# A change to a kernel

A Trainium2 kernel in Tile for eight cores. Each change is traced through the code before it is run; then its result is given, and at the end why.

## The kernel

This version passes the check below. Parts that the changes do not touch are left out, as marked.

~~~python
import ml_dtypes
import numpy as np
import concourse.bass as bass
from concourse import mybir
AF = mybir.ActivationFunctionType
OP = mybir.AluOpType
AX = mybir.AxisListType
F32 = mybir.dt.float32
BF = mybir.dt.bfloat16
FP16 = mybir.dt.float16
I32 = mybir.dt.int32
F32R = mybir.dt.float32r
NPBF = ml_dtypes.bfloat16
N = 3327
T = 26
R = 416
NT = T * 128
HID = 341
GROUPS = [list(range(8))]
QT = [(0, 128), (128, 128), (256, 128), (384, 32)]
HC = [(0, 128), (128, 128), (256, 85)]
# ... lines 22 to 27 stand in the diff
def _tables():
    inv = 1.0 / 10000.0 ** (np.arange(0, 32, 2, dtype=np.float32) / 32)
    fr = np.outer(np.arange(NT, dtype=np.float32), inv)
    emb = np.concatenate([fr, fr], axis=-1)
    cos, sin = np.cos(emb).astype(np.float32), np.sin(emb).astype(np.float32)
# ... lines 33 to 54 left out
class _Blob:
    def __init__(self):
        self.parts, self.off, self.n = [], {}, 0
    def add(self, name, arr):
# ... lines 59 to 63 left out
        self.parts.append(full)
# ... lines 65 to 134 left out
def kernel(tc, ins, outs):
    nc = tc.nc
    out = outs[0]
    V, S, G, TE = nc.vector, nc.scalar, nc.gpsimd, nc.tensor
# ... lines 139 to 143 left out
    sb_cm = tc.tile_pool(name="sb", bufs=1)
    wk_cm = tc.tile_pool(name="wk", bufs=1)
    sb = sb_cm.__enter__()
    wk = wk_cm.__enter__()
    sbp = sb
    pa_cm = tc.tile_pool(name="pa", bufs=1)
    pa = pa_cm.__enter__()
# ... lines 151 to 163 left out
    An = pa1.tile([128, 4, NT], BF, name="An")
# ... lines 165 to 171 left out
    ga = sb.tile([128, 3, 2], BF, name="ga")
    nc.gpsimd.dma_start(ga[:], ins["L0_gnn_gat_a"][:, :, :].rearrange("k (s o) u -> o k (s u)", s=2))
    nc.gpsimd.dma_start(xb[0:127, T - 1, :], ins["x"][3200:N, :])
    adj = ins["adj"]
# ... lines 176 to 189 left out
    wgru, bgru = {}, {}
# ... lines 191 to 200 left out
    lnw = sb.tile([128, 2], BF, name="lnw")
# ... lines 202 to 224 left out
    idb, cenb, bidt, selqt, selut, selkt = (vb[n] for n in ("idb", "cen", "bid", "selq", "selu", "selk"))
    idl = vb["idb2"]
    selet, onesb, s12t = vb["sele"], vb["onesb"], vb["s12"]
    sel96t, nbt, idf = (vf[n] for n in ("sel96", "nb", "idf"))
# ... lines 229 to 231 left out
    AT = pa.tile([128, 432 * T], BF, name="AT")
    MT = pa.tile([128, 432 * T], BF, name="MT")
    ATv = AT[:, : T * R].rearrange("p (t r) -> p t r", r=R)
    MTv = MT[:, : T * R].rearrange("p (t r) -> p t r", r=R)
    ATd = AT[:].rearrange("p (t q) -> p t q", q=432)[:, :, :16]
    MTd = MT[:].rearrange("p (t q) -> p t q", q=432)[:, :, :16]
    hT = sb.tile([128, R], F32, name="hT")
    hThl = sb.tile([128, 2, R], BF, name="hThl")
# ... lines 240 to 243 left out
    uhl = pa.tile([128, T, 35], FP16, name="uhl")
    V.memset(uhl[:], 0.0)
    def split(hl, src, eng_hi):
        if eng_hi is S:
            S.copy(hl[:, 0, :], src)
        else:
            eng_hi.tensor_copy(hl[:, 0, :], src)
        V.tensor_tensor(hl[:, 1, :], src, hl[:, 0, :], OP.subtract)
    ps_cm = tc.tile_pool(name="ps1", bufs=6, space=bass.MemoryType.PSUM)
    ps = ps_cm.__enter__()
    def bank(dt=F32, n=512):
        return ps.tile([128, n], dt, name="b", tag="b")
    bu = ps.tile([128, 512], F32, name="bu", tag="bu", bufs=1)
    be = ps.tile([128, 512], F32, name="be", tag="be", bufs=1)
    st = pa.tile([128, T, 6], F32, name="st")
    mv = pa.tile([128, T, 2], F32, name="mv")
    rs = sb.tile([128, T], F32, name="rs")
    xTa = pa1.tile([128, T, 128], BF, name="xTa")
    def xgroup(t0, t1):
        b = bank(BF, 1024)
        for t in range(t0, t1):
            TE.transpose(b[:, (t - t0) * 128 : (t - t0) * 128 + 128], xb[:, t, :], idb)
        S.copy(xTa[:, t0:t1, :].rearrange("p a b -> p (a b)"), b[:, : (t1 - t0) * 128])
        for t in range(t0, t1):
# ... lines 268 to 275 stand in the diff
    b0 = bank(BF, 1024)
    for k in range(3):
# ... lines 278 to 301 stand in the diff
        eng.tensor_scalar(hn[:, t, :], xb[:, t, :], mv[:, t, 0:1], rs[:, t : t + 1], OP.subtract, OP.mult)
    def hweight(t, eng):
        b = bank()
        TE.matmul(b[:, :384], lhsT=xTa[:, t, :], rhs=rw16[:], start=True, stop=True)
        if eng is S:
            S.activation(hW[:, t, :], b[:, :384], AF.Copy, scale=rs[:, t : t + 1])
        else:
            V.tensor_scalar(hW[:, t, :], b[:, :384], rs[:, t : t + 1], None, OP.mult)
    def ablock(qt):
        r0, rn = QT[qt]
        step = 1024 // rn
        for t0 in range(0, T, step):
            n = min(step, T - t0)
            b = bank(BF, 1024)
            for j in range(n):
                TE.transpose(
                    b[:, j * rn : j * rn + rn], An[:rn, qt, (t0 + j) * 128 : (t0 + j) * 128 + 128], idb[:rn, :rn]
                )
            bv_ = b[:, : n * rn].rearrange("p (t r) -> p t r", r=rn)
            if n < 8:
# ... lines 322 to 328 stand in the diff
        )
    def eblock(qt):
        r0, rn = QT[qt]
        for t in range(T):
            TE.matmul(
                be[:35, r0 : r0 + rn],
                lhsT=uhl[:, t, :],
                rhs=MTv[:, t, r0 : r0 + rn],
# ... lines 337 to 348 stand in the diff
    V.tensor_tensor(mv[:, :, 1], st[:, :, 2], st[:, :, 5], OP.add)
    V.tensor_tensor(dmu[:], dmu[:], dmu[:], OP.mult)
    V.tensor_scalar(mv[:, :, 1], mv[:, :, 1], 1.0 / 128, None, OP.mult)
    V.scalar_tensor_tensor(mv[:, :, 1], dmu[:], 0.25, mv[:, :, 1], OP.mult, OP.add)
    V.tensor_scalar(mv[:, :, 0], mv[:, :, 0], 0.5, None, OP.mult)
    ugroup(0, 26)
# ... lines 355 to 392 stand in the diff
    dmb = dmt.unsqueeze(1).to_broadcast([128, T, 16])
    EG = pa.tile([6, 8, R + 4], FP16, name="EG")
    with tc.collective(replica_groups=GROUPS, shared_outs=[EG[:]], sems=1) as cc:
        (recv,) = cc.sems
        inc = cc.remote_dma_broadcast_einops(EG[0:3], eh[:], remote_sem=recv, repeat="R p f -> S p R f")
        inc += cc.remote_dma_broadcast_einops(EG[3:6], el[:], remote_sem=recv, repeat="R p f -> S p R f")
        cc.wait_inc(recv, inc, acquire=[EG[:]])
    hweight(0, S)
    hweight(1, V)
    S.copy(xTb[:], xTa[:, :, bass.ds(pid * 16, 16)])
    xTbf = xTb[:].rearrange("p a b -> p (a b)")
    bc_ = bank()
    TE.matmul(bc_[:, :R], lhsT=cenb, rhs=xTbf, start=True, stop=True)
    hs = pa.tile([128, R], F32, name="hs")
    S.square(hs[:], bc_[:, :R])
    hweight(2, S)
    hweight(3, V)
    bvx = bank()
    TE.matmul(bvx[:, :R], lhsT=oneso.bitcast(F32R), rhs=hs[:].bitcast(F32R), start=True, stop=True)
    S.activation(hs[:], bvx[:, :R], AF.Ln, bias=eps5[:])
    S.activation(hs[:], hs[:], AF.Exp, scale=-0.5)
    V.tensor_tensor(dgz[:], ATd, dmb, OP.mult)
# ... lines 415 to 422 stand in the diff
    V.tensor_tensor(lw[:, 1:2], lw[:, 1:2], lw[:, 0:1], OP.subtract)
    V.tensor_scalar(lw[:, 1:2], lw[:, 1:2], 1.0 / 31, None, OP.mult)
    bc = bank()
    TE.matmul(bc[:96, 0:2], lhsT=sel96t, rhs=lw[:], start=True, stop=True)
    lw96 = sb.tile([96, 2], F32, name="lw96")
    V.tensor_copy(lw96[:], bc[:96, 0:2])
    negc = sb.tile([96, 1], F32, name="negc")
    V.scalar_tensor_tensor(negc[:], lw96[:, 1:2], nbt, lw96[:, 0:1], OP.mult, OP.subtract)
    EGv = EG[:, :, :R].rearrange("k r (t q) -> k t r q", q=16)
    GA = An[:96, 0, :]
    GT = An[:, 1, : T * 96].rearrange("p (t b) -> p t b", b=96)
    chunks = [(j0, min(512, NT - j0)) for j0 in range(0, NT, 512)]
    def gchunk(j0, n):
        b = bank()
        TE.matmul(b[:96, :n], lhsT=s12t, rhs=EGv[:, j0 // 128 : (j0 + n) // 128], start=True, stop=True)
        ge = pa.tile([96, 512], F32, name="ge", bufs=3)
        V.tensor_scalar(ge[:, :n], b[:96, :n], negc[:], LNCAP, OP.add, OP.min)
        S.activation(GA[:, j0 : j0 + n], ge[:, :n], AF.Exp)
    def gtrans(j0, n):
        t0, m = j0 // 128, n // 128
# ... lines 443 to 467 stand in the diff
    TE.matmul(bo[:96, :R], lhsT=bidt, rhs=ind[:], start=True, stop=True)
    sm = pa.tile([96, R], F32, name="sm")
    V.tensor_scalar(sm[:], bs[:96, :R], 1e-30, None, OP.max)
    pw = pa.tile([96, R], I32, name="pw")
    V.tensor_scalar(pw[:], sm[:].bitcast(I32), 0x7F800000, None, OP.bitwise_and)
    V.tensor_scalar(pw[:], pw[:], -1, 0x7F000000, OP.mult, OP.add)
    oh = pa.tile([96, R], BF, name="oh")
    V.tensor_tensor(oh[:], bo[:96, :R], pw[:].bitcast(F32), OP.mult)
    on1 = pa.tile([96, R], BF, name="on1")
    S.copy(on1[:], bo[:96, :R])
    ohf = pa.tile([96, R], F32, name="ohf")
    V.tensor_tensor(ohf[:], sm[:], pw[:].bitcast(F32), OP.mult)
    S.activation(ohf[:], ohf[:], AF.Ln, scale=3.0)
    S.activation(ohf[:], ohf[:], AF.Exp, scale=-1.0)
    G.tensor_tensor(ohf[:], ohf[:], on1[:], OP.mult)
    ohl = pa.tile([96, 2, R], BF, name="ohl")
# ... lines 484 to 494 stand in the diff
    wT = {}
    for key, t in wgru.items():
        b = bank(BF, 1024)
        for g in range(3):
            TE.transpose(b[:, g * 128 : g * 128 + 128], t[:, g, :], idb)
# ... lines 500 to 517 stand in the diff
    hnf = hn[:].rearrange("p a b -> p (a b)")
    W3 = 3 * R
    def three(ap):
        return ap.rearrange("p (k r) -> p k r", k=3)
    PAb = [three(An[:, 3, i * W3 : i * W3 + W3].bitcast(FP16)) for i in range(2)] + [three(hnf[:, :W3])]
    pcb = [three(xbf[:, i * W3 : i * W3 + W3]) for i in range(2)] + [three(hnf[:, W3 : 2 * W3].bitcast(BF))]
    def mm_hl(dst, w, hl, start, stop):
        TE.matmul(dst, lhsT=w, rhs=hl[:, 0, :], start=start, stop=False)
        TE.matmul(dst, lhsT=w, rhs=hl[:, 1, :], start=False, stop=stop)
    p2_cm = tc.tile_pool(name="ps2", bufs=2, space=bass.MemoryType.PSUM)
    p2 = p2_cm.__enter__()
    es = [p2.tile([128, 512], F32, name=f"es{k}", tag=f"es{k}", bufs=1) for k in range(3)]
    def mbank():
        return p2.tile([128, 512], F32, name="m", tag="m", bufs=1)
# ... lines 532 to 537 left out
    def scale(k):
        b = mbank()
        TE.matmul(b[:, :R], lhsT=selst[:, k, :], rhs=ohl[:, 0, :], start=True, stop=False)
        TE.matmul(b[:, :R], lhsT=selst[:, k, :], rhs=ohl[:, 1, :], start=False, stop=True)
        S.copy(esc[:, k, :], b[:, :R])
    def diag_row():
        b = mbank()
        TE.matmul(b[:, :R], lhsT=onesb, rhs=dg[:].rearrange("p a b -> p (a b)"), start=True, stop=True)
        S.copy(dbc[:], b[:, :R])
    bg = {4: diag_row, 7: lambda: scale(0), 9: lambda: scale(1), 11: lambda: scale(2)}
    ewi, ewh, eb = wT["edge", "ih"], wT["edge", "hh"], gb["edge"]
    def e_hn():
        b = mbank()
        mm_hl(b[:, :R], ewh[:, 256:384], hThl, True, True)
        S.activation(ghb[:], b[:, :R], AF.Identity, scale=0.5, bias=eb[:, 3:4])
    def e_gate(i, dst):
        b = mbank()
        mm_hl(b[:, :R], ewh[:, 128 * i : 128 * i + 128], hThl, True, False)
        mm_hl(b[:, :R], ewi[:, 128 * i : 128 * i + 128], nshl, False, True)
        S.activation(dst[:], b[:, :R], AF.Tanh, scale=0.5, bias=eb[:, i : i + 1])
    def e_n():
        V.scalar_tensor_tensor(ghb[:], gtr[:], 1.0, ghb[:], OP.add, OP.mult)
        b = mbank()
        mm_hl(b[:, :R], ewi[:, 256:384], nshl, True, True)
        V.tensor_tensor(ghb[:], b[:, :R], ghb[:], OP.add)
    bg[13] = e_hn
    bg[15] = lambda: e_gate(0, gtr)
    bg[17] = lambda: e_gate(1, gtz)
    bg[19] = e_n
    bg[20] = lambda: S.activation(gnn[:], ghb[:], AF.Tanh, bias=eb[:, 2:3])
# ... lines 568 to 573 stand in the diff
        at = ATv[:, t, :]
        for k in range(3):
            P = p2.tile([128, 512], F32, name="P", tag="P", bufs=4)
            TE.matmul(
                P[:, :R],
# ... lines 579 to 583 left out
            if k == 2 and t % 8:
                V.tensor_tensor(PA[:, k, :], P[:, :R], at, OP.mult)
            else:
                S.copy(pc[:, k, :], P[:, :R])
                (G if k == 0 else V).tensor_tensor(PA[:, k, :], pc[:, k, :], at, OP.mult)
        PAs[t] = PA
    def gather_es(t):
        for k in (2, 1, 0):
            TE.matmul(
                es[k][:, :R],
                lhsT=hW[:, t, k * 128 : k * 128 + 128],
                rhs=PAs[t][:, k, :],
                start=t == 0,
                stop=t == T - 1,
            )
    products(0)
    products(1)
    for t in range(2, T):
# ... lines 602 to 610 stand in the diff
        V.tensor_tensor(esc[:, k, :], es[k][:, :R], esc[:, k, :], OP.mult)
    V.tensor_tensor(esT[:], esc[:, 0, :], esc[:, 1, :], OP.add)
    V.tensor_tensor(esT[:], esT[:], esc[:, 2, :], OP.add)
    split(eshl, esT[:], S)
    G.tensor_tensor(gnn[:], gnn[:], dbc[:], OP.mult)
    G.tensor_tensor(ed[:], gnn[:], xT[:], OP.add)
    G.tensor_scalar(dh[:], dbc[:], 0.5, None, OP.mult)
# ... lines 618 to 621 left out
    sb2_cm = tc.tile_pool(name="sb2", bufs=1)
    wk2_cm = tc.tile_pool(name="wk2", bufs=1)
    sb = sb2_cm.__enter__()
    wk = wk2_cm.__enter__()
    ps_cm = tc.tile_pool(name="ps3", bufs=8, space=bass.MemoryType.PSUM)
# ... lines 627 to 629 left out
    nhb, ntr, ntz, nnn = (wk.tile([128, R], F32, name=n) for n in ("nhb", "ntr", "ntz", "nnn"))
    wi, wh, bb = wT["node", "ih"], wT["node", "hh"], gb["node"]
    pr, pz, pn, pi = bank3(), bank3(), bank3(), bank3()
    mm_hl(pn[:, :R], wh[:, 256:384], hThl, True, True)
    mm_hl(pr[:, :R], wh[:, 0:128], hThl, True, False)
    mm_hl(pz[:, :R], wh[:, 128:256], hThl, True, False)
    wqT = sb.tile([128, 3, 128], BF, name="wqT")
    b = bank3(BF, 1024)
    for k in range(3):
        TE.transpose(b[:, k * 128 : k * 128 + 128], wqn[:, k, :], idl)
    TE.transpose(b[:, 384:392], rtn[:], idl[:8, :8])
    S.activation(nhb[:], pn[:, :R], AF.Identity, scale=0.5, bias=bb[:, 3:4])
# ... lines 642 to 644 left out
    S.activation(ntr[:], pr[:, :R], AF.Tanh, scale=0.5, bias=bb[:, 0:1])
    V.scalar_tensor_tensor(nhb[:], ntr[:], 1.0, nhb[:], OP.add, OP.mult)
    V.tensor_tensor(nhb[:], pi[:, :R], nhb[:], OP.add)
    S.activation(ntz[:], pz[:, :R], AF.Tanh, scale=0.5, bias=bb[:, 1:2])
    S.activation(nnn[:], nhb[:], AF.Tanh, bias=bb[:, 2:3])
# ... lines 650 to 652 left out
    V.tensor_tensor(ntr[:], hT[:], nnn[:], OP.subtract)
    G.tensor_tensor(tn[:], nnn[:], dbc[:], OP.mult)
# ... lines 655 to 661 left out
    w13T = {w: sb.tile([128, 8, 384], BF, name=w + "T") for w in ("w1", "w3")}
# ... lines 663 to 702 left out
    hh = sb.tile([128, R], F32, name="hh")
# ... lines 704 to 707 left out
    S.activation(r1[:], bv[:, :R], AF.Ln, bias=epst[:, 0:1])
    S.activation(r1[:], r1[:], AF.Exp, scale=-0.5)
# ... lines 710 to 712 left out
    for q, (r0, rn) in enumerate(QT):
        for i in range(2):
            TE.matmul(
                bvv[:rn, q * 64 : q * 64 + 64],
                lhsT=hhl[:, i, r0 : r0 + rn],
# ... lines 718 to 729 left out
    split(khl, k1[:], S)
    ksq = wk.tile([64, R], BF, name="ksq")
    S.square(ksq[:], k1[:])
    kst = sb.tile([97, 2, R + 2], BF, name="kst")
    G.memset(kst[0:96, :, R:], 0.0)
    G.memset(kst[96:97, :, :], 1.0)
    kn = sb.tile([97, 2, 1], F32, name="kn")
    for g in range(2):
# ... lines 738 to 740 left out
        S.copy(kst[0:96, g, :R], b[:96, :R])
        b = bank3()
        TE.matmul(b[:97, :R], lhsT=selut[0:64, g, :], rhs=ksq[:], start=True, stop=True)
        V.tensor_reduce(kn[96:97, g, :], b[96:97, :R], AX.X, OP.max)
    V.tensor_scalar(kst[96:97, :, R : R + 1], kn[96:97], 1.02, None, OP.mult)
    vs = sb.tile([128, 4, 2, 2, 32], BF, name="vs")
    for (pp, q0, q1) in ((128, 0, 3), (32, 3, 4)):
        src = bvv[:pp, q0 * 64 : q1 * 64].rearrange("p (q g d) -> p q g d", g=2, d=32)
        V.tensor_copy(vs[:pp, q0:q1, :, 0, :], src)
        V.tensor_tensor(vs[:pp, q0:q1, :, 1, :], src, vs[:pp, q0:q1, :, 0, :], OP.subtract)
    KR = sb.tile([97, 2, 8, R + 2], BF, name="KR")
# ... lines 752 to 763 stand in the diff
                inc += cc.remote_dma_broadcast_einops(
                    VG[:, q * 8 : q * 8 + rn // 16, g, 0:64],
                    vs[:rn, q, g, :, :].rearrange("p a b -> p (a b)"),
                    remote_sem=recv,
# ... lines 768 to 773 stand in the diff
    q1, q2 = ntr, ntz
    V.tensor_tensor(q1[:], bq[:, :R], cqt[:, 0, :], OP.mult)
    V.tensor_tensor(q2[:], bqr[:, :R], cqt[:, 1, :], OP.mult)
    V.tensor_tensor(q1[:], q1[:], q2[:], OP.add)
    qhl = sb.tile([128, 2, R], BF, name="qhl")
    split(qhl, q1[:], S)
# ... lines 780 to 782 left out
    for h in range(4):
# ... lines 784 to 786 left out
        S.copy(QS[0:96, h, :], b[:96, :R])
# ... lines 788 to 797 left out
    for h in range(4):
        b = bank3()
        TE.matmul(b[:97, :R], lhsT=selut[:, h, :], rhs=qsq[:], start=True, stop=True)
        bqn.append(b)
    V.tensor_reduce(kmx[96:97, :, 0], KR[96:97, :, :, R], AX.X, OP.max)
    V.tensor_scalar(kmx[96:97], kmx[96:97], -1.02 / 260, None, OP.mult)
    sev = sb.tile([97, 1], F32, name="sev")
    G.memset(sev[:], 7.0)
    for h in range(4):
        if h % 2:
            S.activation(QS[96:97, h, :], bqn[h][96:97, :R], AF.Identity, scale=kmx[96:97, h // 2, :], bias=sev[96:97])
        else:
            V.tensor_scalar(QS[96:97, h, :], bqn[h][96:97, :R], kmx[96:97, h // 2, :], 7.0, OP.mult, OP.add)
    for t0, t1 in ((0, 8), (8, 26)):
        for g in range(2):
            dst = KG[:, g, :].rearrange("p (t r q) -> p r t q", r=8, q=16)[:, :, t0:t1]
            V.tensor_copy(dst, KR[:, g, :, :R].rearrange("p r (t q) -> p r t q", q=16)[:, :, t0:t1])
# ... lines 815 to 821 stand in the diff
    def row_max():
        p4_cm = tc.tile_pool(name="ps4", bufs=1, space=bass.MemoryType.PSUM)
        p4 = p4_cm.__enter__()
        mxt = sb.tile([128, 1024], BF, name="mxt")
        nc.sync.dma_start(mxt[:], const("mx_c", mx)[bass.ds(pid, 1)].rearrange("o p n -> (o p) n"))
        mxs = sb.tile([128, 4, 4, 4], F32, name="mxs")
        V.memset(mxs[:], -3e38)
        for h in range(4):
            for q, (r0, rn) in enumerate(QT):
                ntile = 8 * q + (8 if q < 3 else 2)
                for ch in range(q + 1):
                    k0 = ch * 1024
                    kn_ = min(1024, ntile * 128 - k0)
                    b = p4.tile([128, 2, 512], F32, name="sx", tag="sx", bufs=1)
                    for i in range((kn_ + 511) // 512):
                        w = min(512, kn_ - i * 512)
                        diag = ch == q
                        TE.matmul(
                            b[:rn, i, :w],
                            lhsT=QS[0:96, h, r0 : r0 + rn],
# ... lines 842 to 845 left out
                        if diag:
                            TE.matmul(
                                b[:rn, i, :w],
                                lhsT=idb[:rn, :rn],
                                rhs=mxt[:rn, i * 512 : i * 512 + w],
# ... lines 851 to 853 left out
                    src = b[:rn, :, :] if kn_ == 1024 else b[:rn, 0, :kn_]
                    V.tensor_reduce(mxs[:rn, h, q, ch : ch + 1], src, AX.XY if kn_ == 1024 else AX.X, OP.max)
        mxr = sb.tile([128, 4, 4], F32, name="mxr")
        V.tensor_reduce(mxr[:], mxs[:], AX.X, OP.max)
        bt = p4.tile([128, 512], F32, name="bt", tag="bt", bufs=1)
        for q, (r0, rn) in enumerate(QT):
            TE.transpose(bt[:4, r0 : r0 + rn], mxr[:rn, :, q], idf[:rn, :rn])
        mrow = sb.tile([4, R], F32, name="mrow")
        S.copy(mrow[:], bt[:4, :R])
        for h in range(4):
            b = p4.tile([128, 512], F32, name="bt2", tag="bt2", bufs=1)
            TE.matmul(b[:, :R], lhsT=selmt[:, h, :], rhs=mrow[:], start=True, stop=True)
            S.copy(QS[96:97, h, :], b[96:97, :R])
        p4_cm.__exit__(None, None, None)
    def attend(nm, exact):
        p5_cm = tc.tile_pool(name="ps5" + nm, bufs=1, space=bass.MemoryType.PSUM)
        p5 = p5_cm.__enter__()
        def score(dst, t, h, w):
            c0 = 16 * t
# ... lines 873 to 877 left out
        def value(t, h, p):
            TE.matmul(po[h][:, 16 * t : R], lhsT=VG[:, t, h // 2, :], rhs=p, start=t == 0, stop=t == T - 1)
        work = []
        t = 0
        while t < T:
# ... lines 883 to 886 left out
            elif w > 128:
                work.append((256, w, [(t, h) for h in range(4)]))
                t += 1
            else:
                work.append((128, w, [(tt, h) for tt in (t, t + 1) for h in range(4)]))
                t += 2
        def scores(un):
            st_, w, lst = un
            s = p5.tile([128, 1024], F32, name="sa", tag="sa", bufs=2)
            sv = s[:].rearrange("p (a b) -> p a b", b=st_)
            pr = wk.tile([128, 1024], BF, name="pr", bufs=4)
            pv = pr[:].rearrange("p (a b) -> p a b", b=st_)
            for i, (tt, h) in enumerate(lst):
                score(sv[:, i, :w], tt, h, w)
            S.activation(pv[:, :, :w], sv[:, :, :w], AF.Exp)
            if not exact:
                nt = 1 if lst[0][0] == lst[-1][0] else 2
                m = len(lst) // nt
                for i in range(nt):
                    o = w - (R - 16 * lst[i * m][0])
                    V.tensor_tensor(
                        pv[:, i * m : i * m + m, o : o + 16],
                        pv[:, i * m : i * m + m, o : o + 16],
                        cmk.unsqueeze(1).to_broadcast([128, m, 16]),
# ... lines 911 to 913 left out
        def values(un, pv):
            st_, w, lst = un
            for i, (tt, h) in enumerate(lst):
                value(tt, h, pv[:, i, w - (R - 16 * tt) : w])
        hist = []
        for un in work:
            hist.append((un, scores(un)))
            if len(hist) > 2:
                values(*hist.pop(0))
# ... lines 923 to 962 stand in the diff
    def b6(dt=F32, n=512):
        return p6.tile([128, n], dt, name="d", tag="d", bufs=6)
    ba = b6()
    TE.matmul(ba[:, :R], lhsT=wo2[:, 0, :], rhs=ohi[:, 0, :], start=True, stop=False)
    TE.matmul(ba[:, :R], lhsT=wo2[:, 1, :], rhs=ohi[:, 1, :], start=False, stop=False)
    TE.matmul(ba[:, :R], lhsT=woT, rhs=olo[:], start=False, stop=True)
    x2 = sb.tile([128, R], F32, name="x2")
    V.tensor_tensor(x2[:], y[:], ba[:, :R], OP.add)
    sq2 = wk.tile([128, R], F32, name="sq2")
# ... lines 972 to 974 left out
    r2 = wk.tile([128, R], F32, name="r2")
    S.activation(r2[:], bv2[:, :R], AF.Ln, bias=epst[:, 1:2])
    S.activation(r2[:], r2[:], AF.Exp, scale=-0.5)
    fl = sb.tile([128, R], F32, name="fl")
    V.scalar_tensor_tensor(fl[:], x2[:], lnwf[:, 1:2], r2[:], OP.mult, OP.mult)
    flhl = sb.tile([128, 2, R], BF, name="flhl")
    split(flhl, fl[:], S)
    flb = flhl[:, 0, :]
    bl = b6()
    for q, (r0, rn) in enumerate(QT):
        for i in range(2):
            TE.matmul(
                bl[:rn, q * 8 : q * 8 + 8], lhsT=flhl[:, i, r0 : r0 + rn], rhs=rtT[:], start=i == 0, stop=i == 1
            )
    G.tensor_tensor(x1[:], x2[:], x1[:], OP.add)
    VGf = VG[:].rearrange("p a b c -> p (a b c)")
    KRf = KR[:].rearrange("p a b c -> p (a b c)")
    a1s = {}
    up = []
    def first_half(e, c):
# ... lines 995 to 997 left out
        up.append((e, c, h1))
    def silu():
# ... lines 1000 to 1002 left out
        a1 = KRf[:, e * R : e * R + R] if c == 2 else VGf[:, i * R : i * R + R]
        S.activation(a1[:hn_, :], h1[:hn_, :R], AF.Silu)
        a1s[e, c] = a1
# ... lines 1006 to 1012 left out
    V.tensor_reduce(m1[:, :, 0], L[:], AX.X, OP.max)
    Lm = sb.tile([128, 4, 8], F32, name="Lm")
    V.tensor_tensor(Lm[:], L[:], m1[:].to_broadcast([128, 4, 8]), OP.subtract)
    E8 = sb.tile([128, 4, 8], F32, name="E8")
    S.activation(E8[:], Lm[:], AF.Exp)
# ... lines 1018 to 1024 left out
    V.scalar_tensor_tensor(c1[:], Lm[:], 0.0, i8t, OP.is_ge, OP.mult)
    V.tensor_reduce(m1[:, :, 0], c1[:], AX.X, OP.max)
    V.tensor_tensor(c1[:], c1[:], m1[:].to_broadcast([128, 4, 8]), OP.is_ge)
    eq = sb.tile([128, 4, 8], F32, name="eq")
    V.scalar_tensor_tensor(eq[:], c1[:], -1e30, Lm[:], OP.mult, OP.add)
    V.tensor_reduce(m1[:, :, 0], eq[:], AX.X, OP.max)
    c2 = sb.tile([128, 4, 8], F32, name="c2")
    V.tensor_tensor(c2[:], eq[:], m1[:].to_broadcast([128, 4, 8]), OP.is_ge)
    V.tensor_tensor(c2[:], c2[:], i8t, OP.mult)
    V.tensor_reduce(m1[:, :, 0], c2[:], AX.X, OP.max)
    V.tensor_tensor(c2[:], c2[:], m1[:].to_broadcast([128, 4, 8]), OP.is_ge)
    V.tensor_tensor(eq[:], c1[:], c2[:], OP.add)
    V.tensor_reduce(Z[:, :, 0], E8[:], AX.X, OP.add)
    V.tensor_tensor(E8[:], E8[:], eq[:], OP.mult)
    s2 = sb.tile([128, 4, 1], F32, name="s2")
    V.tensor_reduce(s2[:, :, 0], E8[:], AX.X, OP.add)
    V.scalar_tensor_tensor(Z[:], Z[:], 1e-9, s2[:], OP.mult, OP.add)
    V.reciprocal(Z[:], Z[:])
    E16 = sb.tile([128, 4, 8], FP16, name="E16")
    V.tensor_tensor(E16[:], E8[:], Z[:].to_broadcast([128, 4, 8]), OP.mult)
    idh = sb.tile([128, 128], FP16, name="idh")
    G.tensor_copy(idh[:], idl)
    bw = b6(FP16, 1024)
    for q, (r0, rn) in enumerate(QT):
        TE.transpose(bw[:8, r0 : r0 + rn], E16[:rn, q, :], idh[:rn, :rn])
    wr = sb.tile([8, R], FP16, name="wr")
    V.tensor_copy(wr[:], bw[:8, :R])
    acc = p6.tile([128, 512], F32, name="acc", tag="acc", bufs=1)
    pend = []
    def flush():
        a2, e, c, hn_ = pend.pop(0)
# ... lines 1056 to 1066 stand in the diff
            if ahead:
                first_half(*ahead.pop(0))
# ... lines 1069 to 1075 stand in the diff
            else:
                V.tensor_tensor(a2[:hn_, :], h3[:hn_, :R], a1s[e, c][:hn_, :], OP.mult)
            pend.append((a2, e, c, hn_))
            if len(pend) > 2:
                flush()
    while pend:
        flush()
    xo_ = sb.tile([128, R], BF, name="xo_")
    V.tensor_tensor(xo_[:], x1[:], acc[:, :R], OP.add)
    bf_ = b6(BF, 1024)
    for q, (r0, rn) in enumerate(QT):
        TE.transpose(bf_[:rn, q * 128 : q * 128 + 128], xo_[:, r0 : r0 + rn], idl)
# ... lines 1088 to 1090 left out
    OG = VGf[:, :NT].rearrange("p (t c) -> p t c", c=128)
    with tc.collective(replica_groups=GROUPS, shared_outs=[OG], sems=1) as cc:
        (recv,) = cc.sems
        inc = 0
        for q, (r0, rn) in enumerate(QT):
            inc += cc.remote_dma_broadcast_einops(
                OG[:, q * 8 : q * 8 + rn // 16, :],
                of[:rn, q, :],
                remote_sem=recv,
                repeat="R (t rr) c -> S (R rr) t c",
                sizes=dict(rr=16),
            )
        cc.wait_inc(recv, inc, acquire=[OG])
    p6_cm.__exit__(None, None, None)
    nc.sync.dma_start(out[0:3200, :].rearrange("(t p) c -> p t c", p=128), OG[:, :25, :])
    nc.scalar.dma_start(out[3200:N, :], OG[0:127, 25, :])
# ... lines 1107 to 1110 left out
~~~

## The check

Each version is built for the chip and then run in the instruction-level simulator with its race detector on. The run must end, and the outputs must be finite and agree with the reference within bounds. A version can fail by a data race, a semaphore race, a deadlock, NaN or inf, wrong values, a read of memory that it has not written, or a refusal by the build. The simulator fills memory that was never written with NaN and refuses most reads of bytes that still belong to an earlier tile. Tile gives a tile its slot at its first write; tiles of one tag take their slots in the order in which the code first writes them, while other ready work may be reordered; a deadlock over slots is found when the kernel is built.

## Change 1, to the kernel above

~~~diff
--- before.py
+++ after.py
@@ -22,6 +22,8 @@
 CAPV = float(2 ** 20)
 LN2 = float(np.log(2.0))
 LNCAP = float(np.log(CAPV))
+BIG = 6e4
+SPACE = -1.0
 THR = CAPV * (1 - 2.0 ** -10)
 def input_shard_spec():
     return {}
@@ -268,8 +270,8 @@
             V.bn_stats(st[:, t, :], xb[:, t, :])
     def ugroup(t0, t1):
         for t in range(t0, t1):
-            TE.matmul(bu[:, t * 3 : t * 3 + 3], lhsT=xTa[:, t, :], rhs=rwh[:], start=True, stop=False)
-            TE.matmul(bu[:, t * 3 : t * 3 + 3], lhsT=xTa[:, t, :], rhs=rwl[:], start=False, stop=True)
+            TE.matmul(bu[:, t * 6 : t * 6 + 6], lhsT=xTa[:, t, :], rhs=rwh[:], start=True, stop=False)
+            TE.matmul(bu[:, t * 6 : t * 6 + 6], lhsT=xTa[:, t, :], rhs=rwl[:], start=False, stop=True)
     xgroup(0, 6)
     xgroup(6, 12)
     gwT = pa.tile([128, 3, 128], BF, name="gwT")
@@ -278,24 +280,25 @@
         TE.transpose(b0[:, k * 128 : k * 128 + 128], gw[:, k, :], idb)
     V.tensor_copy(gwT[:].rearrange("p a b -> p (a b)"), b0[:, :384])
     rw16 = pa.tile([128, 384], FP16, name="rw16")
-    rwh = pa.tile([128, 3], BF, name="rwh")
-    rwl = pa.tile([128, 3], BF, name="rwl")
+    rwh = pa.tile([128, 6], BF, name="rwh")
+    rwl = pa.tile([128, 6], BF, name="rwl")
     b2 = bank()
     b3 = bank()
     TE.matmul(b2[:, :384], lhsT=cenb, rhs=gw[:].rearrange("p a b -> p (a b)"), start=True, stop=True)
-    S.copy(rw16[:], b2[:, :384])
-    xgroup(12, 19)
     b1 = bank()
     for k in range(3):
-        TE.matmul(b1[:, k : k + 1], lhsT=gwT[:, k, :], rhs=ga[:, k, 0:1], start=True, stop=True)
-    rw3 = pa.tile([128, 3], F32, name="rw3")
-    V.tensor_copy(rw3[:], b1[:, 0:3])
-    rw2 = pa.tile([128, 9], BF, name="rw2")
-    V.tensor_copy(rw2[:, 0:3], rw3[:])
-    rwr = pa.tile([128, 3], F32, name="rwr")
-    V.tensor_tensor(rwr[:], rw3[:], rw2[:, 0:3], OP.subtract)
-    V.tensor_copy(rw2[:, 3:6], rwr[:])
-    V.tensor_tensor(rw2[:, 6:9], rwr[:], rw2[:, 3:6], OP.subtract)
+        for i in range(2):
+            c = 3 * i + k
+            TE.matmul(b1[:, c : c + 1], lhsT=gwT[:, k, :], rhs=ga[:, k, i : i + 1], start=True, stop=True)
+    S.copy(rw16[:], b2[:, :384])
+    rw3 = pa.tile([128, 6], F32, name="rw3")
+    V.tensor_copy(rw3[:], b1[:, 0:6])
+    rw2 = pa.tile([128, 18], BF, name="rw2")
+    V.tensor_copy(rw2[:, 0:6], rw3[:])
+    rwr = pa.tile([128, 6], F32, name="rwr")
+    V.tensor_tensor(rwr[:], rw3[:], rw2[:, 0:6], OP.subtract)
+    V.tensor_copy(rw2[:, 6:12], rwr[:])
+    V.tensor_tensor(rw2[:, 12:18], rwr[:], rw2[:, 6:12], OP.subtract)
     hn = pa1.tile([128, T, 128], FP16, name="hn")
     hW = pa.tile([128, T, 384], FP16, name="hW")
     def hnat(eng, t):
@@ -322,7 +325,7 @@
                 V.tensor_copy(ATv[:, t0 : t0 + n, r0 : r0 + rn], bv_)
             else:
                 S.copy(ATv[:, t0 : t0 + n, r0 : r0 + rn], bv_)
-            V.tensor_scalar(MTv[:, t0 : t0 + n, r0 : r0 + rn], bv_, 0.0, None, OP.is_gt)
+            V.tensor_scalar(MTv[:, t0 : t0 + n, r0 : r0 + rn], bv_, 0.0, None, OP.not_equal)
         d0, d1 = 8 * qt, min(T, 8 * qt + 8)
         V.tensor_tensor(
             MTd[:, d0:d1, :], MTd[:, d0:d1, :], dmt.unsqueeze(1).to_broadcast([128, d1 - d0, 16]), OP.mult
@@ -337,12 +340,12 @@
                 start=t == 0,
                 stop=t == T - 1,
             )
+    xgroup(12, 19)
+    for i in range(3):
+        TE.matmul(b3[:, 0:6], lhsT=cenb, rhs=rw2[:, 6 * i : 6 * i + 6], start=i == 0, stop=i == 2)
+    V.tensor_copy(rwh[:], b3[:, 0:6])
+    V.tensor_tensor(rwl[:], b3[:, 0:6], rwh[:], OP.subtract)
     xgroup(19, 26)
-    ablock(0)
-    for i in range(3):
-        TE.matmul(b3[:, 0:3], lhsT=cenb, rhs=rw2[:, 3 * i : 3 * i + 3], start=i == 0, stop=i == 2)
-    V.tensor_copy(rwh[:], b3[:, 0:3])
-    V.tensor_tensor(rwl[:], b3[:, 0:3], rwh[:], OP.subtract)
     dmu = pa.tile([128, T], F32, name="dmu")
     V.tensor_tensor(mv[:, :, 0], st[:, :, 1], st[:, :, 4], OP.add)
     V.tensor_tensor(dmu[:], st[:, :, 1], st[:, :, 4], OP.subtract)
@@ -355,38 +358,39 @@
     S.activation(rs[:], mv[:, :, 1], AF.Ln, bias=eps5[:])
     S.activation(rs[:], rs[:], AF.Exp, scale=-0.5)
     u = pa.tile([128, T, 3], F32, name="u")
-    def uprep():
-        V.tensor_tensor(
-            u[:],
-            bu[:, : 3 * T].rearrange("p (t k) -> p t k", k=3),
-            rs[:].unsqueeze(2).to_broadcast([128, T, 3]),
-            OP.mult,
-        )
-        V.tensor_copy(uhl[:, :, 0:3], u[:])
-        V.tensor_tensor(uhl[:, :, 32:35], u[:], uhl[:, :, 0:3], OP.subtract)
-    uprep()
-    for t in range(20, 26):
+    u2 = pa.tile([128, T, 3], F32, name="u2")
+    buv = bu[:, : 6 * T].rearrange("p (t k) -> p t k", k=6)
+    rsb = rs[:].unsqueeze(2).to_broadcast([128, T, 3])
+    V.tensor_tensor(u[:], buv[:, :, 0:3], rsb, OP.mult)
+    V.tensor_scalar(uhl[:, :, 0:3], u[:], BIG, -BIG, OP.min, OP.max)
+    V.tensor_tensor(uhl[:, :, 32:35], u[:], uhl[:, :, 0:3], OP.subtract)
+    for t in range(9, 26):
         hnat(G, t)
+    ablock(0)
     ablock(3)
+    for t in range(4):
+        hnat(V, t)
     ablock(1)
     eblock(0)
     eblock(3)
+    for t in range(4, 9):
+        hnat(V, t)
     ablock(2)
     eblock(1)
     eblock(2)
     e3 = pa.tile([3, R], F32, name="e3")
     S.copy(e3[:], be[32:35, :R])
-    V.tensor_tensor(e3[:], be[0:3, :R], e3[:], OP.add)
+    V.scalar_tensor_tensor(e3[:], be[0:3, :R], -4 * BIG, e3[:], OP.max, OP.add)
     eo = pa.tile([3, R], F32, name="eo")
     V.scalar_tensor_tensor(eo[:], e3[:], 0.2, e3[:], OP.mult, OP.max)
     eh = pa.tile([3, R + 4], FP16, name="eh")
     el = pa.tile([3, R + 4], FP16, name="el")
     G.memset(eh[:, R:], 0.0)
     G.memset(el[:, R:], 0.0)
-    V.tensor_copy(eh[:, :R], eo[:])
-    V.tensor_tensor(el[:, :R], eo[:], eh[:, :R], OP.subtract)
-    V.tensor_reduce(eh[:, R : R + 1], eo[:], AX.X, OP.max)
-    V.tensor_reduce(eh[:, R + 1 : R + 2], eo[:], AX.X, OP.min)
+    V.tensor_scalar(eh[:, :R], eo[:], BIG, None, OP.min)
+    V.scalar_tensor_tensor(el[:, :R], eo[:], BIG, eh[:, :R], OP.min, OP.subtract)
+    V.tensor_reduce(eh[:, R : R + 1], eh[:, :R], AX.X, OP.max)
+    V.tensor_reduce(eh[:, R + 1 : R + 2], eh[:, :R], AX.X, OP.min)
     xTb = pa.tile([128, T, 16], BF, name="xTb")
     dg = pa.tile([128, T, 16], BF, name="dg")
     dgz = pa.tile([128, T, 16], BF, name="dgz")
@@ -415,8 +419,23 @@
     V.tensor_tensor(dg[:], ATd, dgz[:], OP.subtract)
     V.tensor_copy(ATd, dgz[:])
     V.tensor_tensor(hT[:], bc_[:, :R], hs[:], OP.mult)
-    for t in range(4, 8):
+    split(hThl, hT[:], V)
+    for t in range(4, 12):
         hweight(t, S if t % 2 else V)
+    V.tensor_tensor(u2[:], buv[:, :, 3:6], rsb, OP.mult)
+    bn = bank()
+    for t in range(T):
+        TE.matmul(bn[:, :R], lhsT=hn[:, t, :], rhs=ATv[:, t, :], start=t == 0, stop=t == T - 1)
+    gb = {}
+    for g in ("edge", "node"):
+        t = sb.tile([128, 4], F32, name="gb" + g)
+        G.tensor_tensor(t[:, 0:2], bgru[g, "ih"][:, 0:2], bgru[g, "hh"][:, 0:2], OP.add)
+        G.tensor_scalar(t[:, 0:2], t[:, 0:2], 0.5, None, OP.mult)
+        G.tensor_copy(t[:, 2:3], bgru[g, "ih"][:, 2:3])
+        G.tensor_scalar(t[:, 3:4], bgru[g, "hh"][:, 2:3], 0.5, None, OP.mult)
+        gb[g] = t
+    lnwf = sb.tile([128, 2], F32, name="lnwf")
+    G.tensor_copy(lnwf[:], lnw[:])
     lw = sb.tile([3, 2], F32, name="lw")
     V.tensor_reduce(lw[:, 1:2], EG[0:3, :, R], AX.X, OP.max)
     V.tensor_reduce(lw[:, 0:1], EG[0:3, :, R + 1], AX.X, OP.min)
@@ -443,25 +462,21 @@
         b = bank(BF, 1024)
         for t in range(m):
             TE.transpose(b[:, t * 96 : t * 96 + 96], GA[:, (t0 + t) * 128 : (t0 + t) * 128 + 128], idb[:96, :96])
-        V.tensor_copy(An[:, 1, t0 * 96 : (t0 + m) * 96], b[:, : m * 96])
-    nh = 8
+        S.copy(An[:, 1, t0 * 96 : (t0 + m) * 96], b[:, : m * 96])
+    nh = 12
+    bs = be
+    def sums(j0, n):
+        for t in range(j0 // 128, (j0 + n) // 128):
+            TE.matmul(bs[:96, :R], lhsT=GT[:, t, :], rhs=MTv[:, t, :], start=t == 0, stop=t == T - 1)
     for i, (j0, n) in enumerate(chunks):
         gchunk(j0, n)
-        if i % 2 == 0:
-            hweight(nh, S)
-            nh += 1
+        if i >= 1:
+            gtrans(*chunks[i - 1])
         if i >= 2:
-            gtrans(*chunks[i - 2])
-    gtrans(*chunks[5])
+            sums(*chunks[i - 2])
     gtrans(*chunks[6])
-    bs = be
-    for t in range(T):
-        TE.matmul(bs[:96, :R], lhsT=GT[:, t, :], rhs=MTv[:, t, :], start=t == 0, stop=t == T - 1)
-    for t in range(20):
-        hnat(G if t % 4 == 3 else V, t)
-    while nh < 20:
-        hweight(nh, S if nh % 2 else V)
-        nh += 1
+    sums(*chunks[5])
+    sums(*chunks[6])
     ind = pa.tile([96, R], BF, name="ind")
     V.tensor_scalar(ind[:], bs[:96, :R], THR, None, OP.is_lt)
     bo = bank()
@@ -484,11 +499,8 @@
     G.tensor_copy(ohl[:, 0, :], ohf[:])
     G.tensor_tensor(ohl[:, 1, :], ohf[:], ohl[:, 0, :], OP.subtract)
     while nh < T:
-        hweight(nh, S)
+        hweight(nh, S if nh % 2 else V)
         nh += 1
-    bn = bank()
-    for t in range(T):
-        TE.matmul(bn[:, :R], lhsT=hn[:, t, :], rhs=ATv[:, t, :], start=t == 0, stop=t == T - 1)
     nshl = pa.tile([128, 2, R], BF, name="nshl")
     S.preload_act_table_set("exp_and_others")
     split(nshl, bn[:, :R], S)
@@ -500,18 +512,7 @@
         w = sb.tile([128, 384], BF, name="wT" + key[0] + key[1])
         S.copy(w[:], b[:, :384])
         wT[key] = w
-    split(hThl, hT[:], G)
     G.tensor_copy(xT[:], xTbf)
-    gb = {}
-    for g in ("edge", "node"):
-        t = sb.tile([128, 4], F32, name="gb" + g)
-        G.tensor_tensor(t[:, 0:2], bgru[g, "ih"][:, 0:2], bgru[g, "hh"][:, 0:2], OP.add)
-        G.tensor_scalar(t[:, 0:2], t[:, 0:2], 0.5, None, OP.mult)
-        G.tensor_copy(t[:, 2:3], bgru[g, "ih"][:, 2:3])
-        G.tensor_scalar(t[:, 3:4], bgru[g, "hh"][:, 2:3], 0.5, None, OP.mult)
-        gb[g] = t
-    lnwf = sb.tile([128, 2], F32, name="lnwf")
-    G.tensor_copy(lnwf[:], lnw[:])
     esc = An[:, 2, : 6 * R].bitcast(F32).rearrange("p (k r) -> p k r", k=3)
     ps_cm.__exit__(None, None, None)
     xbf = xb[:].rearrange("p a b -> p (a b)")
@@ -568,6 +569,46 @@
     bg[21] = lambda: V.tensor_tensor(gtr[:], hT[:], gnn[:], OP.subtract)
     bg[22] = lambda: V.scalar_tensor_tensor(gtz[:], gtz[:], 1.0, gtr[:], OP.add, OP.mult)
     bg[23] = lambda: V.scalar_tensor_tensor(gnn[:], gtz[:], 0.5, gnn[:], OP.mult, OP.add)
+    nacc = hnf[:, 2 * W3 :].bitcast(BF)
+    nind = sbp.tile([128, 3], F32, name="nind")
+    nib = sbp.tile([128, 1], BF, name="nib")
+    fs = sbp.tile([3, 32], FP16, name="fs")
+    FS = sbp.tile([3, 8, 32], FP16, name="FS")
+    fc = sbp.tile([3, 2], F32, name="fc")
+    fcb = sbp.tile([3, 1], BF, name="fcb")
+    slowf = sbp.tile([128, 1], I32, name="slowf")
+    def pair(i):
+        return AT[:, 2 * R * i : 2 * R * i + 2 * R]
+    def fold(i):
+        V.tensor_tensor(nacc, nacc if i > 1 else pair(0), pair(i), OP.min)
+    def local_flag():
+        V.tensor_scalar(nacc, nacc, 0.0, None, OP.is_lt, OP.max, accum_out=nind[:, 0:1])
+        uf = u[:].rearrange("p a b -> p (a b)")
+        for i, sg in ((1, 1.0), (2, -1.0)):
+            V.tensor_scalar(nacc[:, : 3 * T], uf, sg, None, OP.mult, OP.max, accum_out=nind[:, i : i + 1])
+        for i in (1, 2):
+            V.scalar_tensor_tensor(nind[:, 0:1], nind[:, i : i + 1], BIG, nind[:, 0:1], OP.is_ge, OP.max)
+        V.tensor_copy(nib[:], nind[:, 0:1])
+        b = mbank()
+        TE.matmul(b[:, 0:1], lhsT=onesb, rhs=nib[:], start=True, stop=True)
+        V.tensor_copy(fs[:], b[0:3, 0:1].to_broadcast([3, 32]))
+    def send_flag():
+        with tc.collective(replica_groups=GROUPS, shared_outs=[FS[:]], sems=1) as cc:
+            (recv,) = cc.sems
+            inc = cc.remote_dma_broadcast_einops(FS[:], fs[:], remote_sem=recv, repeat="R p f -> S p R f")
+            cc.wait_inc(recv, inc, acquire=[FS[:]])
+    def range_flag():
+        V.tensor_tensor(fc[:, 0:1], lw[:, 0:1], lw[:, 0:1], OP.mult)
+        V.tensor_scalar(fc[:, 0:1], fc[:, 0:1], 46000.0**2, None, OP.is_gt)
+        V.scalar_tensor_tensor(fc[:, 0:1], lw[:, 1:2], SPACE, fc[:, 0:1], OP.is_gt, OP.max)
+    def global_flag():
+        V.tensor_reduce(fc[:, 1:2], FS[:, :, 0], AX.X, OP.max)
+        V.tensor_tensor(fcb[:], fc[:, 0:1], fc[:, 1:2], OP.add)
+        b = mbank()
+        TE.matmul(b[:, 0:1], lhsT=onesb[0:3, :], rhs=fcb[:], start=True, stop=True)
+        V.tensor_scalar(slowf[:], b[:, 0:1], 0.0, None, OP.is_gt)
+    checks = {t: (lambda t=t: fold(t - 1)) for t in range(2, 14)}
+    checks.update({14: local_flag, 16: send_flag, 18: range_flag, 24: global_flag})
     PAs = {}
     def products(t):
         PA, pc = PAb[t % 3], pcb[t % 3]
@@ -602,9 +643,104 @@
         products(t)
         if t in bg:
             bg[t]()
+        if t in checks:
+            checks[t]()
         gather_es(t - 2)
     gather_es(T - 2)
     gather_es(T - 1)
+    def general():
+        f32 = lambda ap: ap.bitcast(F32)
+        urow = f32(hnf)[0:T, 0:768].rearrange("p (s c) -> p s c", s=6)
+        acc = f32(hnf)[:, 768 : 768 + 8 * T].rearrange("p (t c) -> p t c", c=8)
+        offd = hnf[:, 2048:2176].bitcast(BF)
+        V.tensor_scalar(offd, idl, -1.0, 1.0, OP.mult, OP.add)
+        ud = tc.dram_tile([6, NT], F32, name="ud")
+        for i in range(6):
+            b = mbank()
+            TE.transpose(b[:T, :128], (u2 if i > 2 else u)[:, :, i % 3], idf)
+            V.tensor_copy(urow[:, i, :], b[:T, :128])
+            nc.sync.dma_start(ud[i, :].rearrange("(t p) -> t p", p=128), urow[:, i, :])
+        UB = [f32(An[:, 2 * i : 2 * i + 2, :].rearrange("p a b -> p (a b)")) for i in range(2)]
+        row = xTa[:].rearrange("p a b -> p (a b)")
+        junk = f32(xbf)
+        V.memset(row, 0.0)
+        for k in range(3):
+            for i in range(2):
+                nc.sync.dma_start(UB[i], ud[3 * i + k, :].partition_broadcast(128))
+            for t in range(T):
+                n = min(128, N - 128 * t)
+                if n < 128:
+                    V.memset(row, 0.0)
+                nc.sync.dma_start(row[:n, :N], adj[128 * t : 128 * t + n, :])
+                blk = row[:, 128 * t : 128 * t + 128]
+                V.tensor_tensor(blk, blk, offd, OP.mult)
+                for hf in range(2):
+                    c0 = 1664 * hf
+                    for i in range(2):
+                        for sg in range(2):
+                            c = 4 * hf + 2 * i + sg
+                            V.scalar_tensor_tensor(
+                                junk,
+                                row[:, c0 : c0 + 1664],
+                                0.0,
+                                UB[i][:, c0 : c0 + 1664],
+                                OP.is_lt if sg else OP.is_gt,
+                                OP.mult,
+                                accum_out=acc[:, t, c : c + 1],
+                            )
+            V.tensor_tensor(acc[:, :, 0:4], acc[:, :, 0:4], acc[:, :, 4:8], OP.add)
+            V.tensor_tensor(acc[:, :, 4], acc[:, :, 0], acc[:, :, 3], OP.add)
+            V.tensor_tensor(acc[:, :, 5], acc[:, :, 1], acc[:, :, 2], OP.add)
+            V.scalar_tensor_tensor(st[:, :, k], acc[:, :, 4], 0.2, acc[:, :, 4], OP.mult, OP.max)
+            V.scalar_tensor_tensor(st[:, :, 3 + k], acc[:, :, 5], 0.2, acc[:, :, 5], OP.mult, OP.max)
+        a1, a2, mx_, mxb = (f32(xbf)[:, R * i : R * i + R] for i in range(4))
+        den = f32(An[:, 0, :])[:, 0:R]
+        mr = f32(An[:, 0, :])[:, R : R + 4]
+        mrow = f32(An[:, 0, :])[0:1, 2 * R : 3 * R]
+        w = An[:, 1, 0:R].bitcast(FP16)
+        onef = f32(An[:, 0, :])[:, 3 * R : 3 * R + 128]
+        V.memset(onef, 1.0)
+        def logits(t, k):
+            at = ATv[:, t, :]
+            V.tensor_scalar(a1, at, 0.0, st[:, t, k : k + 1], OP.is_gt, OP.mult)
+            V.tensor_scalar(a2, at, 0.0, st[:, t, 3 + k : 4 + k], OP.is_lt, OP.mult)
+            V.tensor_tensor(a1, a1, a2, OP.add)
+            V.tensor_scalar(a2, at, 0.0, -9e15, OP.is_equal, OP.mult)
+            V.tensor_tensor(a1, a1, a2, OP.add)
+        for k in range(3):
+            V.memset(mx_, -3e38)
+            V.memset(den, 0.0)
+            for t in range(T):
+                logits(t, k)
+                V.tensor_tensor(mx_, mx_, a1, OP.max)
+            for q, (r0, rn) in enumerate(QT):
+                b = mbank()
+                TE.transpose(b[:rn, :128], mx_[:, r0 : r0 + rn], idf)
+                V.tensor_reduce(mr[:rn, q : q + 1], b[:rn, :128], AX.X, OP.max)
+            b = mbank()
+            for q, (r0, rn) in enumerate(QT):
+                TE.transpose(b[:1, r0 : r0 + rn], mr[:rn, q : q + 1], idf[:rn, :rn])
+            V.tensor_copy(mrow, b[:1, :R])
+            b = mbank()
+            TE.matmul(b[:, :R], lhsT=onef[0:1, :], rhs=mrow, start=True, stop=True)
+            V.tensor_copy(mxb, b[:, :R])
+            for t in range(T):
+                logits(t, k)
+                V.tensor_tensor(a1, a1, mxb, OP.subtract)
+                V.tensor_scalar(a1, a1, -100.0, None, OP.max)
+                S.activation(a2, a1, AF.Exp)
+                V.tensor_tensor(den, den, a2, OP.add)
+                V.tensor_tensor(w, a2, ATv[:, t, :], OP.mult)
+                TE.matmul(
+                    es[k][:, :R], lhsT=hW[:, t, k * 128 : k * 128 + 128], rhs=w, start=t == 0, stop=t == T - 1
+                )
+            b = mbank()
+            TE.matmul(b[:, :R], lhsT=onef, rhs=den, start=True, stop=True)
+            V.tensor_scalar(a1, b[:, :R], 3.0, None, OP.mult)
+            V.reciprocal(esc[:, k, :], a1)
+    sv_ = nc.values_load(slowf[0:1, 0:1], min_val=0, max_val=1)
+    with tc.If(sv_ > 0):
+        general()
     esT = sbp.tile([128, R], F32, name="esT")
     eshl = sbp.tile([128, 2, R], BF, name="eshl")
     for k in range(3):
@@ -752,12 +888,9 @@
     KG = sb.tile([97, 2, NT], BF, name="KG")
     VG = sb.tile([128, T, 2, 128], BF, name="VG")
     G.memset(VG[:, :, :, 64:128], 1.0)
-    with tc.collective(replica_groups=GROUPS, shared_outs=[KR[:]], sems=1) as cc:
-        (recv,) = cc.sems
-        inc = cc.remote_dma_broadcast_einops(KR[:], kst[:], remote_sem=recv, repeat="R p k f -> S p k R f")
-        cc.wait_inc(recv, inc, acquire=[KR[:]])
-    with tc.collective(replica_groups=GROUPS, shared_outs=[VG[:]], sems=1) as cc:
-        (recv,) = cc.sems
+    with tc.collective(replica_groups=GROUPS, shared_outs=[KR[:], VG[:]], sems=2) as cc:
+        recvk, recv = cc.sems
+        inck = cc.remote_dma_broadcast_einops(KR[:], kst[:], remote_sem=recvk, repeat="R p k f -> S p k R f")
         inc = 0
         for q, (r0, rn) in enumerate(QT):
             for g in range(2):
@@ -768,6 +901,7 @@
                     repeat="R (t rr) c -> S (R rr) t c",
                     sizes=dict(rr=16),
                 )
+        cc.wait_inc(recvk, inck, acquire=[KR[:]])
         cc.wait_inc(recv, inc, acquire=[VG[:]])
     y = sb.tile([128, R], F32, name="y")
     V.tensor_tensor(y[:], xc[:, :R], r1[:], OP.mult)
@@ -815,7 +949,7 @@
     ps_cm.__exit__(None, None, None)
     ohi = sb.tile([128, 2, R], BF, name="ohi")
     olo = sb.tile([128, R], BF, name="olo")
-    dmin = sb.tile([128, 4, 1], F32, name="dmin")
+    dmin = sb.tile([128, 4, 2], F32, name="dmin")
     flag = sb.tile([128, 1], I32, name="flag")
     lgb = sb.tile([128, 1], F32, name="lgb")
     V.memset(lgb[:], LN2 * (127 - 0.043))
@@ -923,40 +1057,43 @@
         while hist:
             values(*hist.pop(0))
         p5_cm.__exit__(None, None, None)
-    def smallest(po):
+    def normalise(nm):
+        rcs = []
         for h in range(4):
-            V.tensor_reduce(dmin[64:65, h, :], po[h][64:65, :R], AX.X, OP.min)
-        V.tensor_reduce(dmin[64:65, 0, :], dmin[64:65, :, 0], AX.X, OP.min)
-        V.tensor_scalar(flag[64:65], dmin[64:65, 0, :], 1e-30, None, OP.is_lt)
+            rc = wk.tile([128, R], F32, name="rc", bufs=4)
+            den = po[h][64:128, :R]
+            S.activation(rc[0:64, :], den.bitcast(I32), AF.Exp, scale=-LN2 * 2.0**-23, bias=lgb[0:64], accum_out=dmin[0:64, h, 0:1])
+            S.activation(rc[64:128, :], den.bitcast(I32), AF.Exp, scale=-LN2 * 2.0**-23, bias=lgb[64:128])
+            rcs.append(rc)
+        V.tensor_reduce(dmin[0:1, 0, 1:2], dmin[0:1, :, 0], AX.X, OP.add)
+        V.tensor_scalar(flag[0:1], dmin[0:1, 0, 1:2], 1e30, None, OP.is_gt)
+        ons = []
+        for h in range(4):
+            rc = rcs[h]
+            o = 64 * (h % 2)
+            V.tensor_tensor(rc[:], po[h][:, :R], rc[:], OP.mult)
+            tq = wk.tile([64, R], F32, name="tq", bufs=2)
+            V.scalar_tensor_tensor(tq[:], rc[64:128, :], 3.0, rc[64:128, :], OP.subtract, OP.mult)
+            on = wk.tile([128, R], F32, name="on", bufs=3)
+            V.scalar_tensor_tensor(on[o : o + 64, :], tq[:], 3.0, rc[0:64, :], OP.add, OP.mult)
+            ons.append(on)
+            if h < 3:
+                S.copy(ohi[o : o + 64, h // 2, :], on[o : o + 64, :])
+            else:
+                V.tensor_copy(ohi[o : o + 64, h // 2, :], on[o : o + 64, :])
+            (V if h > 1 else G).tensor_tensor(
+                olo[32 * h : 32 * h + 32, :], on[o : o + 32, :], ohi[o : o + 32, h // 2, :], OP.subtract
+            )
     pv_cm = tc.tile_pool(name="psv", bufs=1, space=bass.MemoryType.PSUM)
     pvp = pv_cm.__enter__()
     po = [pvp.tile([128, 512], F32, name=f"po{h}", tag=f"po{h}", bufs=1) for h in range(4)]
     attend("a", False)
-    smallest(po)
-    rcs = []
-    rv = nc.values_load(flag[64:65, 0:1], min_val=0, max_val=1)
+    normalise("a")
+    rv = nc.values_load(flag[0:1, 0:1], min_val=0, max_val=1)
     with tc.If(rv > 0):
         row_max()
         attend("b", True)
-    for h in range(4):
-        rc = wk.tile([128, R], F32, name="rc", bufs=4)
-        den = po[h][64:128, :R]
-        S.activation(rc[0:64, :], den.bitcast(I32), AF.Exp, scale=-LN2 * 2.0**-23, bias=lgb[0:64])
-        S.activation(rc[64:128, :], den.bitcast(I32), AF.Exp, scale=-LN2 * 2.0**-23, bias=lgb[64:128])
-        rcs.append(rc)
-    ons = []
-    for h in range(4):
-        rc = rcs[h]
-        V.tensor_tensor(rc[:], po[h][:, :R], rc[:], OP.mult)
-        tq = wk.tile([64, R], F32, name="tq", bufs=2)
-        V.scalar_tensor_tensor(tq[:], rc[64:128, :], 3.0, rc[64:128, :], OP.subtract, OP.mult)
-        on = wk.tile([128, R], F32, name="on", bufs=2)
-        o = 64 * (h % 2)
-        V.scalar_tensor_tensor(on[o : o + 64, :], tq[:], 3.0, rc[0:64, :], OP.add, OP.mult)
-        S.copy(ohi[o : o + 64, h // 2, :], on[o : o + 64, :])
-        (G if h < 3 else V).tensor_tensor(
-            olo[32 * h : 32 * h + 32, :], on[o : o + 32, :], ohi[o : o + 32, h // 2, :], OP.subtract
-        )
+        normalise("b")
     pv_cm.__exit__(None, None, None)
     p6_cm = tc.tile_pool(name="ps6", bufs=1, space=bass.MemoryType.PSUM)
     p6 = p6_cm.__enter__()
@@ -1056,11 +1193,18 @@
         TE.matmul(
             acc[:, :R], lhsT=w2T[:hn_, e, c, :], rhs=a2[:hn_, :], start=(e == 0 and c == 0), stop=(e == 7 and c == 2)
         )
-    for e in range(8):
+    flws = []
+    def weigh(e):
         bwb = p6.tile([128, 512], F32, name="bwb", tag="bwb", bufs=1)
         TE.matmul(bwb[:, :R], lhsT=selet[:, e, :], rhs=wr[:], start=True, stop=True)
-        flw = wk.tile([128, R], BF, name="flw", bufs=2)
+        flw = wk.tile([128, R], BF, name="flw", bufs=3)
         V.tensor_tensor(flw[:], bwb[:, :R], flb, OP.mult)
+        flws.append(flw)
+    weigh(0)
+    for e in range(8):
+        if e < 7:
+            weigh(e + 1)
+        flw = flws[e]
         for c, (h0, hn_) in enumerate(HC):
             h3 = b6()
             TE.matmul(h3[:hn_, :R], lhsT=w13T["w3"][:, e, h0 : h0 + hn_], rhs=flw[:], start=True, stop=True)
@@ -1069,7 +1213,7 @@
             if up:
                 silu()
             a2 = wk.tile([128, R], BF, name="a2", bufs=4)
-            if c == 2 and 1 < e < 7:
+            if c == 2 and 3 < e < 7:
                 h3b = wk.tile([128, R], BF, name="h3b", bufs=2)
                 S.copy(h3b[:hn_, :], h3[:hn_, :R])
                 G.tensor_tensor(a2[:hn_, :], h3b[:hn_, :], a1s[e, c][:hn_, :], OP.mult)
~~~

### Trace

1. Hunks in order.
   - Constants `BIG = 6e4` and `SPACE = -1.0`.
   - `ugroup` goes to six columns per t in bank `bu`; `rwh`, `rwl`, `rw3`, `rwr` become [128,6] and `rw2` [128,18].
   - `MTv` uses `not_equal`; `xgroup(12,19)`, the `b3` matmuls, `ablock(0)` and the `hnat` calls move.
   - New tile `u2`; clipped `uhl`, `e3`, `eh`, `el`.
   - `split(hThl...)`, `bn`, `gb`, `lnwf` move up; `sums` is spread over the chunk loop on bank `be`.
   - New flag code (`nacc`, `nind`, `fs`, `FS`, `fc`, `slowf`), a collective, and `general()` under an If.
   - The KR and VG collectives merge with two sems; `normalise` replaces `smallest`; `weigh(e + 1)` runs ahead with `flw` bufs=3.

2. Projection shapes. `bu[:, t * 6 : t * 6 + 6]` at t=0 is columns 0:6, at t=13 78:84, at t=25 150:156, under 512. Each t runs a start matmul and then a stop matmul, so one start clearing the bank's written bits finds no open group in it. `b1` gets c = 3i+k, 0 to 5; `rw3` copies 0:6; `rw2` thirds are 0:6, 6:12, 12:18, matching `6 * i`. All written before `ugroup(0, 26)`.

3. Are all x tiles and `hn` tiles made before use? `xgroup` runs 0-6, 6-12, 12-19, 19-26 ahead of `mv` and `ugroup`. `hnat` covers 9..25, 0..3, 4..8, which is 26, before the moved `bn` matmuls. `ATv` for `bn` is read after `V.tensor_copy(ATd, dgz[:])`, so the off-diagonal content is what it sees. Closed.

4. Bank slots of tag "b" (six). `b3` is first written after `xgroup(12,19)`'s tile; slots go by first write. `bn` now lives until `split(nshl, bn...)`, and `bo` for part of that time; four remain for `gchunk`, `gtrans`, `hweight`, each evacuated at once. No cycle. `hweight` covers 0..3, 4..11, then 12..25.

5. Chunks: seven. `gtrans` does 0..5 in the loop and 6 after; `sums` does 0..4, then 5 and 6. Its start is t=0, its stop t=25, and bank `be` holds no other group then. `e3` read `be` earlier, and the overlap is tracked. `GT` for chunk i-2 was written by `S.copy` one trip before. Good.

6. fp16 range: `uhl` is clipped at 60000, below 65504. `el` is `min(eo, BIG) - eh`. The scalar-tensor op on `be[0:3]` has a single PSUM input. Legal.

7. Flag arithmetic. `hnf[:, 2 * W3 :]` has 3328-2496 = 832 columns, as does `pair(i)`; `fold` gets i=1 at t=2 and i=12 at t=13, ending at 13*832 = 10816 = T*R. The `PAb[2]` and `pcb[2]` regions stop at 2496. `fs` is fully written by the broadcast copy before it is sent, and `FS` is acquired before `global_flag`. The m bank is used at t=13, 14, 15 in turn with a read after each use.

8. What value does the flag take? `lw[:, 1:2]` is (max-min)/31, at least 0, and the test is `SPACE` -1.0 with `is_gt`. It is always true, so `fc` is 1, `slowf` is 1, and `general()` runs on every core. The slow path must therefore be right; it contains no collective.

9. Memory in `general()`. As fp32, `hnf` has 1664 columns: `urow` 0:768, `acc` 768:976, `offd` at 1024:1088. Disjoint. `UB[0]` spans An rows 0-1, `UB[1]` rows 2-3, 3328 fp32 each. `UB[1]` destroys `esc` in row 2; is `esc` needed? `V.reciprocal(esc[:, k, :], a1)` rewrites all three k, and only after the k loop that reads `UB` has ended. `den`, `mr`, `mrow`, `onef` end at column 1376 of 1664 in row 0, and `w` is in row 1. `a1, a2, mx_, mxb` use 4*416 = 1664 of `xbf`. `row` lies on dead data: `xTa` was consumed by `ugroup`, `xTb` and `hweight`. The declarations of `dbc`, `xT` and `gnn` are left out; their `[:]` use looks like that of tiles, but the printed lines do not settle it.

10. Row loads. t=0: n=128, `row[:128, :3327]`; column 3327 keeps the memset zero. t=25: n=127, memset again, partition 127 zero. Would the sync DMA cast? The Trainium skill says a cast needs the GpSimd queue. `ins["adj"]`'s dtype is not printed, but `out` is stored from a BF tile on sync and `lnw` is loaded as BF and then widened on chip, which points to bf16 inputs. `ud` is written for six rows before its broadcasts; the dependency is tracked on the DRAM tile.

11. Mathematics. c = 4hf+2i+sg; the halves are added; column 4 is (adj>0)u + (adj<0)u2, column 5 the opposite pairing. `st[:, t, k]` is then the score of node 128t+p, the same node index as `ATv`'s partition. The fast path's e is likewise the off-diagonal sum of u over a row's neighbours, and `offd` removes the diagonal. With nonnegative entries, column 4 reduces to the fast score. `logits` puts -9e15 at zeros; after subtraction, the floor of -100 keeps exp finite and effectively zero. An all-zero row has den 3328 and weight zero: finite. `esc` becomes 1/(3 sum), agreeing with `scale=3.0` in the fast path.

12. Engines in `general()`. Transposes are fp32 with `idf`, out [26,128], [rn,128], [1,rn]; matmul pairs are fp32/fp32 and fp16/fp16. Tag m has one slot, and each tile is evacuated before the next first write. `es[k]` restarts at t==0 after its earlier stop. The accumulating `scalar_tensor_tensor` needs an add reduction; the Trainium skill does not say which reduction it takes, and `acc` is fp32.

13. Remainder. Separate `recvk` and `recv` cannot satisfy each other's waits. `normalise("a")` writes `dmin[0:64, h, 0:1]` before partition 0 is reduced; the 1e30 limit mirrors the former 1e-30, and `lgb` caps a reciprocal near 2^127. `rc` has four slots for four live tiles; `on` has three, each dead after its h. `flw` has e and e+1 live in three slots; `bwb` is read straight away; p6 still totals 6+1+1 banks.

14. Forecast: the riskiest new access is `UB[1]` over `esc`, closed by `V.reciprocal(esc[:, k, :], a1)`. The forced slow path is long but consistent on the printed lines. Remaining doubt sits in the accumulating vector ops, the DRAM tile and the unseen declarations. A pass is expected.

Verdict before the run: it passes the check (chance of passing: 68 in 100).

### Result

The version passed the check.

## Why change 1 passed

A near version read memory that it had not written, or went out of bounds:

~~~text
concourse.bass_interp.WorkerFailure: Worker process crashed during simulation: 3 (exit code 1)
Worker 3 raised RuntimeError: Attempt to read data for sbuf tensor fs_970 (id: 95) accessed memory that's partially uninitialized
~~~

From that version to this one:

~~~diff
--- before.py
+++ after.py
@@ -24,5 +24,5 @@
 LNCAP = float(np.log(CAPV))
 BIG = 6e4
-SPACE = 74.0
+SPACE = -1.0
 THR = CAPV * (1 - 2.0 ** -10)
 def input_shard_spec():
@@ -592,5 +592,5 @@
         b = mbank()
         TE.matmul(b[:, 0:1], lhsT=onesb, rhs=nib[:], start=True, stop=True)
-        V.tensor_copy(fs[:, 0:1], b[0:3, 0:1])
+        V.tensor_copy(fs[:], b[0:3, 0:1].to_broadcast([3, 32]))
     def send_flag():
         with tc.collective(replica_groups=GROUPS, shared_outs=[FS[:]], sems=1) as cc:
~~~

The riskiest place is the new flag exchange. `fs` is a [3, 32] FP16 tile, and `cc.remote_dma_broadcast_einops(FS[:], fs[:], ...)` sends all 32 columns of its three partitions. This version fills them all with `V.tensor_copy(fs[:], b[0:3, 0:1].to_broadcast([3, 32]))`, which repeats the one flag column of the PSUM bank.

The near version wrote only `fs[:, 0:1]`. Columns 1 to 31 stayed unwritten, and the push read them as well: "Attempt to read data for sbuf tensor fs_970 ... partially uninitialized". That `global_flag` uses only `FS[:, :, 0]` does not help, because the sender reads the whole source. The rule comes from the message and the check: a send like this one, with `repeat=`, reads every byte of its source access pattern, and each must have been written.

The two versions also differ in `SPACE`. At -1.0 the test `lw[:, 1:2]` `is_gt` `SPACE` is true for any non-negative spacing, so `general()` runs. The pass thus covers the slow path, whose riskiest reuse, `UB[1]` over `esc`, is repaired by `V.reciprocal(esc[:, k, :], a1)` before `esc` is read. `SPACE` plays no part in the near version's fault, since `send_flag` runs at t=16 in either version. This simulator pass settles nothing about the chip.

The trace in hindsight. The forecast was right. Step 7 decided it: "`fs` is fully written by the broadcast copy before it is sent" is the line that separates the two versions, though step 14 named `UB[1]` over `esc` as the riskiest access instead. Step 8 correctly found the slow path forced, and step 9 closed its reuse of `esc`.

Recounted: 832 columns for `nacc` and `pair`, ending at 12 · 832 + 832 = 10816 = 26 · 416; `urow`, `acc` and `offd` within 1664. One step is too broad: step 6 says that `uhl` is clipped at 60000, but only `uhl[:, :, 0:3]` is, and `uhl[:, :, 32:35]` takes `u` minus that part with no clip. 

Steps 9 and 10 rested on left-out declarations (`dbc`, `xT`, `gnn`; the dtype of `adj`), and step 12 on the accumulating form. The pass settles those doubts for the simulator.

To carry over. When a small tile is added only to be sent to other cores, compare the region written with the whole source pattern of the send, even if the receiver uses one column.
